# A change to a kernel

A Trainium2 kernel in raw Bass. Each change is traced through the code before it is run; then its result is given, and at the end why.

## The inputs

From the reference program:

~~~python
kernel_name = 'mk_xattn_ffn_d2_seqx_r4_66ac8f'
~~~

The reference program's inputs, by name, type and shape:

~~~text
x: float32 [2, 1024, 256]
ctx_1024: float32 [2, 64, 256]
L0_xattn_W_q: float32 [256, 256]
L0_xattn_W_k: float32 [256, 256]
L0_xattn_W_v: float32 [256, 256]
L0_xattn_W_fc: float32 [256, 256]
L0_ffn_gate_w: float32 [8, 256]
L0_ffn_experts_gate_up: float32 [8, 704, 256]
L0_ffn_experts_down: float32 [8, 256, 352]
L0_ffn_shared_gate_w: float32 [704, 256]
L0_ffn_shared_up_w: float32 [704, 256]
L0_ffn_shared_down_w: float32 [256, 704]
L0_ffn_shared_expert_gate_w: float32 [1, 256]
L1_xattn_Wq: float32 [256, 256]
L1_xattn_bq: float32 [256]
L1_xattn_Wk: float32 [256, 256]
L1_xattn_bk: float32 [256]
L1_xattn_Wv: float32 [256, 256]
L1_xattn_bv: float32 [256]
L1_xattn_Wo: float32 [256, 256]
L1_xattn_bo: float32 [256]
L1_ffn_Wr: float32 [8, 256]
L1_ffn_A: float32 [8, 64, 256]
L1_ffn_Bw: float32 [8, 256, 64]
~~~

## The kernel

This version passes the check below. Parts that the changes do not touch are left out, as marked.

~~~python
import concourse.bass as bass
from concourse import mybir
from contextlib import ExitStack
F32 = mybir.dt.float32
I32 = mybir.dt.int32
ALU = mybir.AluOpType
ACT = mybir.ActivationFunctionType
AX = mybir.AxisListType
ds = bass.ds
P = 128
B, S, D = 2, 1024, 256
NT = B * S // P
TB = NT // B
KD = D // P
UT = 2
UN = UT * P
NU = NT // UT
H, DH, SK = 16, 16, 64
HH = H // 2
E, I = 8, 352
KI = 3
IR = [P, P, I - 2 * P]
SI = 704
KS = 6
# ... lines 25 to 30 stand in the diff
R = 64
KR = E * R // P
EPS = 1e-5
SCALE = DH ** -0.5
def wait(engine, sem, value):
    if isinstance(value, int) and value <= 0:
        return
    engine.wait_ge(sem, value)
# ... lines 39 to 52 left out
class LayerNorm:
    def __init__(self, nc, ctx, name, mem):
        self.nc, self.mem = nc, mem
# ... lines 56 to 62 left out
    def stats(self, dve, x, i, b, first=None):
# ... lines 64 to 73 left out
        nc.vector.tensor_scalar(m["nmean"][:, b, :], m["mv"][:, b, :, 0], -1.0, None, ALU.mult).then_inc(self.var_ready, 1)
        nc.vector.tensor_scalar(m["var"][:, b, :], m["mv"][:, b, :, 1], EPS, None, ALU.add).then_inc(self.var_ready, 1)
    def rstd(self, pool, i, b):
# ... lines 77 to 81 left out
        nc.gpsimd.tensor_tensor(m["shift"][:, b, :], m["nmean"][:, b, :], m["rstd"][:, b, :], ALU.mult).then_inc(self.rstd_ready, 1)
# ... lines 83 to 90 left out
class KeysValues:
    def __init__(self, nc, ctx, name, mem, banks, wk, wv, w_here, w_count, bk, bv, kb, vb,
                 first=False):
        sem = lambda n: ctx.enter_context(nc.semaphore(f"{name}_{n}"))
        self.kT_ready, self.kT_sb, self.v_ready, self.vb_zero, self.done = (
            sem("kT_ready"), sem("kT_sb"), sem("v_ready"), sem("vb_zero"), sem("kv_done"))
        self.nc, self.mem, self.wk, self.wv, self.w_here, self.w_count = nc, mem, wk, wv, w_here, w_count
# ... lines 98 to 104 stand in the diff
        pe.wait_ge(self.w_here, self.w_count)
        for hf in range(KD):
            for k in range(KD):
                last = nc.tensor.matmul(self.psK[:, hf, :], self.wk[:, k, hf * P:(hf + 1) * P], mem["ctxT"][:, k, :],
# ... lines 109 to 128 left out
    def scalar(self, act):
        nc = self.nc
        act.wait_ge(self.kT_ready, 1)
        for hf in range(KD):
            if self.bk is None:
                nc.scalar.activation(self.mem["kT"][:, hf, :], self.psK[:, hf, :], ACT.Copy).then_inc(self.kT_sb, 1)
# ... lines 135 to 137 left out
    def keys(self, dve):
        nc = self.nc
        for b in range(B):
            nc.vector.memset(self.vb[b][:, :, :], 0.0).then_inc(self.vb_zero, 1)
        dve.wait_ge(self.kT_sb, KD)
        for b in range(B):
            for hf in range(KD):
                nc.vector.tensor_tensor(
                    self.kb[b][:, hf, :].rearrange("p (h k) -> p h k", h=HH),
                    self.mem["kT"][:, hf, b * SK:(b + 1) * SK].unsqueeze(1).to_broadcast([P, HH, SK]),
                    self.mem["head_of_row"][:, :].unsqueeze(2).to_broadcast([P, HH, SK]), ALU.mult).then_inc(self.done, 1)
    def values(self, dve):
        nc = self.nc
        dve.wait_ge(self.vb_zero, B)
        dve.wait_ge(self.v_ready, 1)
        for b in range(B):
            for h2 in range(2):
                rows = slice(h2 * SK, (h2 + 1) * SK)
# ... lines 156 to 176 stand in the diff
    kb, vb = kv.kb, kv.vb
    def other_work(engine_name, n):
        if tail is not None and n in tail[engine_name]:
            tail[engine_name][n]()
    def program(engine, name, steps, before, after):
        def unit(i, b, first, last):
            prev = None if first and b == 0 else ((i, 0) if b else (i - 1, 1))
            prev2 = None if first else (i - 1, b)
            nxt = None if last and b == 1 else ((i, 1) if b == 0 else (i + 1, 0))
            nxt2 = None if last else (i + 1, b)
            for s in range(4):
                steps(i, b, s, prev, prev2, nxt, nxt2)
                if last:
                    other_work(name, 4 * b + s)
        before()
        over_units(engine, unit)
        after()
    with nc.Block() as block:
        if loads is not None:
            @block.sync
            def _(sp):
                loads(sp)
        @block.tensor
        def _(pe):
# ... lines 201 to 207 stand in the diff
                                                   mem["ident"][:, :])
                last.then_inc(xt_ready, 1)
# ... lines 210 to 216 stand in the diff
                                                start=(k == 0), stop=(k == KD - 1))
                last.then_inc(q_ready, 1)
            def scores(i, b, s):
                u = 2 * i + b
                t, hf = s // 2, s % 2
                wait(pe, qT_ready, KD * u + KD)
                wait(pe, sub_done, 4 * u + s - 1)
                nc.tensor.matmul(psS[s % 2][:, :], qT[:, b, hf, t * P:(t + 1) * P], kb[b][:, hf, :],
# ... lines 225 to 269 stand in the diff
                pe.wait_ge(w_here, w_count)
# ... lines 271 to 283 stand in the diff
            def normalise(i, b):
                wait(act, xt_ready, 2 * i + b - 1)
                ln.normalise(act, x, i, b)
            def copy_xT(i, b):
# ... lines 288 to 290 left out
                nc.scalar.activation(xT[:, b, :, :], psXT[:, :, :], ACT.Copy).then_inc(xT_ready, 1)
            def copy_q(i, b):
                u = 2 * i + b
                wait(act, q_ready, u + 1)
                wait(act, s_ready, 4 * u - 4)
                for hf in range(KD):
                    if bq is None:
                        nc.scalar.activation(qT[:, b, hf, :], psQ[:, hf, :], ACT.Copy).then_inc(qT_ready, 1)
                    else:
                        nc.scalar.activation(qT[:, b, hf, :], psQ[:, hf, :], ACT.Identity,
                                             bias=bq[:, hf:hf + 1]).then_inc(qT_ready, 1)
            def exps(i, b, s):
                wait(act, sub_done, 4 * (2 * i + b) + s + 1)
                nc.scalar.activation(pw[:, s, :], pw[:, s, :], ACT.Exp, scale=SCALE).then_inc(exp_done, 1)
            def copy_pT(i, b, s):
# ... lines 306 to 343 stand in the diff
            heads = lambda a: a.rearrange("p (h k) -> p h k", h=HH)
            def shift(i, b, s):
                u = 2 * i + b
                mx = mem["mx"][:, s % 2, :]
                wait(dve, s_ready, 4 * u + s + 1)
                nc.vector.tensor_reduce(mx, heads(psS[s % 2][:, :]), AX.X, ALU.max).then_inc(max_done, 1)
                wait(dve, max_done, 4 * u + s + 1)
# ... lines 351 to 365 stand in the diff
                nc.vector.tensor_tensor(rows, psW[:, :, :], rows, ALU.add).then_inc(resid_done, 1)
            def add_experts(i, b):
                u = 2 * i + b
                if combine is not None:
                    wait(dve, y_here[b], 64 * i + 64)
                    for j in range(2):
                        for t in range(UT):
                            rows = x[:, ds(tile0(i, b) + t, 1), :].squeeze(1)
                            nc.vector.scalar_tensor_tensor(rows, mem["yg"][:, b, t, j, :],
                                                           combine["w"][:, j, ds(tile0(i, b) + t, 1)], rows,
                                                           ALU.mult, ALU.add).then_inc((y1_added, y2_added)[j], 1)
                        wait(dve, (y1_added, y2_added)[j], UT * u + UT)
# ... lines 378 to 393 stand in the diff
                if x_here is not None:
                    dve.wait_ge(*x_here[0])
                add_experts(0, 0)
                ln.stats(dve, x, 0, 0)
                if combine is None:
                    kv.keys(dve)
                kv.values(dve)
                add_experts(0, 1)
                ln.stats(dve, x, 0, 1)
# ... lines 403 to 411 stand in the diff
        @block.gpsimd
        def _(pool):
            def gather(i, b, n):
                wait(pool, y2_added, UT * (2 * i + b - 1))
                t, j = n // 2, n % 2
                tl = tile0(i, b) + t
# ... lines 418 to 438 stand in the diff
                    add_bias(*nxt)
            def before():
                kv.gpsimd(pool)
                if combine is not None:
# ... lines 443 to 446 left out
                if bo is not None:
                    add_bias(0, 0)
                ln.rstd(pool, 0, 1)
# ... lines 450 to 459 stand in the diff
                    for b in range(B):
                        prev = None if i + b == 0 else ((i, 0) if b else (i - 1, 1))
                        nxt = None if (i, b) == (pairs - 1, 1) else ((i, 1) if b == 0 else (i + 1, 0))
                        nxt2 = (i + 1, b) if i + 1 < pairs else None
                        nxt3 = (i + 1, 1) if b == 0 else (i + 2, 0)
                        for s in range(4):
                            steps(i, b, s, prev, None, nxt, nxt2)
                            if i == pairs - 1:
# ... lines 468 to 474 stand in the diff
    def link(ins):
        nonlocal n
        n += 1
        ins.then_inc(sem, 1)
        dve.wait_ge(sem, n)
    wide = lambda a: a.unsqueeze(len(shape) - 1).to_broadcast(shape)
    v = nc.vector
    for src, top, hot in ((p, top1, hot1), (rest, top2, hot2)):
        link(v.tensor_reduce(top, src, AX.X, ALU.max))
        link(v.tensor_tensor(key, src, wide(top), ALU.is_equal))
        link(v.tensor_tensor(key, key, rev, ALU.mult))
        link(v.tensor_reduce(kmax, key, AX.X, ALU.max))
# ... lines 487 to 490 left out
def xattn_ffn_kernel(nc, x_in, ctxT_in, wq0, wk0, wv0, wo0, gate_in, egu_in, edown_in, sgate_in, sup_in, sdown_in,
                     wq1, bq1, wk1, bk1, wv1, bv1, wo1, bo1, wr_in, a_in, bw_in, out):
    ctx = ExitStack()
    with ctx:
        def sb(name, shape, dt=F32):
            return ctx.enter_context(nc.sbuf_tensor(name, shape, dt))
        def sem(name):
            return ctx.enter_context(nc.semaphore(name))
        psum = [ctx.enter_context(nc.psum_tensor(f"bank{n}", [P, 512], F32)) for n in range(8)]
        xg_dram = nc.dram_tensor("expert_rows_in", [SLOTS, D], F32, kind="Internal").ap()
        yg_dram = nc.dram_tensor("expert_rows_out", [SLOTS, D], F32, kind="Internal").ap()
        x = sb("x", [P, NT, D])
        xn2 = sb("xn2", [P, NT, D])
        mem = {
            "ident": sb("ident", [P, P]), "ones_row": sb("ones_row", [1, P]),
            "head_of_row": sb("head_of_row", [P, HH]), "ctxT": sb("ctxT", [P, KD, B * SK]), "ctx2": sb("ctx2", [P, KD, B, P]),
            "kT": sb("kT", [P, KD, B * SK]),
# ... lines 508 to 515 stand in the diff
        mem["oT"] = big[:, 0:1024].rearrange("p (b k n) -> p b k n", b=2, k=KD)
        mem["yg"] = big[:, 1024:3072].rearrange("p (b t j n) -> p b t j n", b=2, t=UT, j=2)
        wq = [sb("wq", [P, KD, D])] * 2
        wo = [sb("wo", [P, KD, D])] * 2
        wk = sb("wk", [P, KD, D])
# ... lines 521 to 527 stand in the diff
        bo_all = sb("bo_all", [P, D])
        gw = sb("gw", [P, KD, E + 1])
        egu = sb("egu", [P, KD, E * 2 * I])
        edn = sb("edn", [P, KI, E * D])
        sgu = sb("sgu", [P, 2, KD, SI])
        sdn = sb("sdn", [P, KS, D])
        x_first, x_rest, kv0_in, attn0_in, attn1_in, router_in, shared_in, expert_in, ffn1_in = (
            sem("x_first"), sem("x_rest"), sem("kv0_in"), sem("attn0_in"), sem("attn1_in"), sem("router_in"), sem("shared_in"), sem("expert_in"), sem("ffn1_in"))
        made, zero_made, rows_zeroed = sem("made"), sem("zero_made"), sem("rows_zeroed")
        split = lambda a: a.rearrange("(k p) n -> p k n", p=P)
        with nc.Block() as block:
            @block.sync
            def _(sp):
# ... lines 541 to 544 left out
                sp.dma_start(wo[0][:, :, :], split(wo0)).then_inc(attn0_in, 16)
# ... lines 546 to 558 left out
            def _(pool):
                nc.gpsimd.memset(mem["ident"][:, :], 0.0).then_inc(made, 1)
# ... lines 561 to 564 left out
                nc.gpsimd.affine_select(out=mem["head_of_row"][:, :], in_=mem["head_of_row"][:, :], compare_op=ALU.is_ge,
                                        fill=0.0, base=0, pattern=[[-DH, HH]], channel_multiplier=1).then_inc(made, 1)
                pool.wait_ge(made, 6)
                nc.gpsimd.affine_select(out=mem["head_of_row"][:, :], in_=mem["head_of_row"][:, :], compare_op=ALU.is_ge,
                                        fill=0.0, base=DH - 1, pattern=[[DH, HH]], channel_multiplier=-1).then_inc(made, 1)
                pool.wait_ge(made, 7)
        def load_ffn0(sp):
# ... lines 572 to 577 left out
            sp.dma_start(xg_dram.rearrange("(c p) d -> p c d", p=P),
                         zeros[:, :].unsqueeze(1).to_broadcast([P, NB, D])).then_inc(rows_zeroed, 16)
# ... lines 580 to 588 left out
        xt_ready, xT_ready, lg_ready = sem("r_xt_ready"), sem("r_xT_ready"), sem("r_lg_ready")
# ... lines 590 to 596 left out
        before = sb("before", [P, P])
# ... lines 598 to 606 left out
        cst, rt, ex_done, masked, ranked, routed, scattered = (
            sem("cst"), sem("rt"), sem("ex_done"), sem("masked"), sem("ranked"), sem("routed"), sem("scattered"))
        g_ready, u_ready, silu_done, h_done, d_ready, sh_added = (
            sem("sh_g_ready"), sem("sh_u_ready"), sem("sh_silu_done"), sem("sh_h_done"), sem("sh_d_ready"), sem("sh_added"))
        u_copied = sem("sh_u_copied")
# ... lines 612 to 622 left out
        bx_in, bt_ready, bT_done, bg_ready, bu_ready, bsilu, bh_done, bht_ready, bhT_done, by_ready, by_done, by_out = (
            [sem(f"bx_in{c}") for c in range(2)], sem("bt_ready"), sem("bT_done"), sem("bg_ready"), sem("bu_ready"),
            sem("bsilu"), sem("bh_done"), sem("bht_ready"), sem("bhT_done"), sem("by_ready"), sem("by_done"),
            [sem(f"by_out{c}") for c in range(2)])
# ... lines 627 to 635 left out
                last = nc.tensor.transpose(psum[0][:, k * P:(k + 1) * P], xg[:, c, k * P:(k + 1) * P], mem["ident"][:, :])
            last.then_inc(bt_ready, 1)
        def copy_rows(i, c):
# ... lines 639 to 641 left out
            nc.scalar.activation(xgT[:, c, :, :], psum[0][:, 0:D].rearrange("p (k n) -> p k n", k=KD), ACT.Copy).then_inc(bT_done, 1)
        with nc.Block() as block:
# ... lines 644 to 656 left out
            def _(pool):
                nc.gpsimd.iota(rev[:, :], [[-1, E]], base=E, channel_multiplier=0, allow_small_or_imprecise_dtypes=True).then_inc(cst, 1)
# ... lines 659 to 661 left out
                nc.gpsimd.memset(before[:, :], 1.0).then_inc(cst, 1)
# ... lines 663 to 666 left out
                def hidden(n):
                    rows = SR[n % KS]
                    wait(pool, silu_done, n + 1)
                    wait(pool, u_copied, n + 1)
                    nc.gpsimd.tensor_tensor(hT[0:rows, n // KS, n % KS, :], up_s[0:rows, n % 2, :],
                                            act_s[0:rows, n % 2, :], ALU.mult).then_inc(h_done, 1)
# ... lines 673 to 687 left out
            def _(act):
                def normalise(n):
                    ln.normalise(act, x, n // 2, n % 2, UT * n, xn2[:, UT * n:UT * n + UT, :])
                def copy(n):
                    wait(act, xt_ready, n + 1)
                    nc.scalar.activation(xn2T[:, :, n * UN:(n + 1) * UN],
                                         psum[4 + n % 2][:, :].rearrange("p (k n) -> p k n", k=KD), ACT.Copy).then_inc(xT_ready, 1)
                def silu(n):
                    rows = SR[n % KS]
                    wait(act, g_ready, n + 1)
                    wait(act, h_done, n - 1)
                    nc.scalar.activation(act_s[0:rows, n % 2, :], psum[n % 2][0:rows, :], ACT.Silu).then_inc(silu_done, 1)
                def copy_up(n):
                    rows = SR[n % KS]
                    wait(act, u_ready, n + 1)
                    nc.scalar.activation(up_s[0:rows, n % 2, :], psum[2 + n % 2][0:rows, :], ACT.Copy).then_inc(u_copied, 1)
                for n in range(2):
                    normalise(n)
                for n in range(2 * KS):
# ... lines 707 to 712 left out
                    if n == KS:
                        act.wait_ge(rt, 2)
                        nc.scalar.activation(hot["p"][:, :, :], hot["p"][:, :, :], ACT.Exp).then_inc(ex_done, 1)
                        nc.scalar.activation(col["sg"][:, :], lg[:, :, E], ACT.Exp, scale=-1.0).then_inc(ex_done, 1)
# ... lines 717 to 720 left out
            def _(pe):
# ... lines 722 to 737 left out
                def up(n):
                    g, j = n // KS, n % KS
                    rows = SR[j]
# ... lines 741 to 791 left out
            def _(dve):
# ... lines 793 to 796 left out
                def link(ins):
                    nonlocal n
                    n += 1
                    ins.then_inc(rt, 1)
                    dve.wait_ge(rt, n)
# ... lines 802 to 815 left out
                v.tensor_tensor(hot["mask"][:, :, :], hot["hot1"][:, :, :], hot["hot2"][:, :, :], ALU.add).then_inc(masked, 1)
# ... lines 817 to 836 left out
                def hidden(n):
                    rows = SR[n % KS]
# ... lines 839 to 841 left out
                    v.tensor_tensor(hT[0:rows, n // KS % 2, n % KS, :], psum[2 + n % 2][0:rows, :],
                                    act_s[0:rows, n % 2, :], ALU.mult).then_inc(h_done, 1)
                def add(g):
                    for t in range(4):
                        wait(dve, d_ready, 4 * g + 2 * (t // 2) + 2)
                        rows = x[:, 4 * g + t, :]
                        v.scalar_tensor_tensor(rows, psum[4 + t // 2][:, (t % 2) * D:(t % 2 + 1) * D],
                                               col["sg"][:, 4 * g + t:4 * g + t + 1], rows, ALU.mult, ALU.add).then_inc(sh_added, 1)
# ... lines 850 to 856 left out
        with nc.Block() as block:
# ... lines 858 to 874 left out
            def _(pe):
                pe.wait_ge(expert_in, 48)
                def half(i, c, w, bank, done, taken, e):
# ... lines 878 to 883 left out
                    last.then_inc(done, 1)
# ... lines 885 to 889 left out
                        last = nc.tensor.transpose(psum[5][0:IR[k], k * P:(k + 1) * P], hh[:, c, k * P:k * P + IR[k]], mem["ident"][:, :])
# ... lines 891 to 931 left out
            def _(act):
# ... lines 933 to 937 left out
                def copy_h(i, c):
# ... lines 939 to 942 left out
                    nc.scalar.activation(hgT[0:IR[2], c, 2, :], psum[5][0:IR[2], 2 * P:3 * P], ACT.Copy).then_inc(bhT_done, 1)
# ... lines 944 to 958 left out
            def _(dve):
                def hidden(i, c):
# ... lines 961 to 964 left out
                    nc.vector.tensor_tensor(hh[:, c, :], psum[3 + c][:, 0:I], hg[:, c, :], ALU.mult).then_inc(bh_done, 1)
                def take_y(i, c):
# ... lines 967 to 970 left out
                    nc.vector.tensor_copy(yy[:, c, :], psum[6][:, 0:D]).then_inc(by_done, 1)
# ... lines 972 to 987 left out
        fa = space(KR * D).rearrange("p (k n) -> p k n", k=KR)
        fb = space(KR * D).rearrange("p (k n) -> p k n", k=KR)
        fbg = space(B * KR * D).rearrange("p (b k n) -> p b k n", b=B, k=KR)
        wb = space(B * KD * D).rearrange("p (b k n) -> p b k n", b=B, k=KD)
        xcol = space(B * KD * P).rearrange("p (b k n) -> p b k n", b=B, k=KD)
        fo = space(2 * UT * D).rearrange("p (b t n) -> p b t n", b=2, t=UT)
        fs = space(2 * UT * D).rearrange("p (b t n) -> p b t n", b=2, t=UT)
        row = space(B * D).rearrange("p (b n) -> p b n", b=B)
        wr = sb("wr", [P, KD, E])
        gt = {n: sb("gt_" + n, [P, B, E]) for n in ("p", "key", "hot1", "rest", "hot2", "gate")}
        gc = {n: sb("gc_" + n, [P, B]) for n in ("top1", "top2", "kmax", "d", "e", "den", "inv", "nmean", "var", "rstd", "shift")}
        gcol = sb("gcol", [P, B, KR])
        g_stats, g_mv = sb("g_stats", [1, B, 6]), sb("g_mv", [1, B, 2])
        f_row, f_rstd, f_rowT, f_col, f_lg, f_g, f_exp, f_gcol, f_scaled, f_w, f_wb, f_sum = (
            sem(n) for n in ("f_row", "f_rstd", "f_rowT", "f_col", "f_lg", "f_g", "f_exp", "f_gcol", "f_scaled", "f_w",
                             "f_wb", "f_sum"))
        v = nc.vector
        links = 0
        def link(ins):
            nonlocal links
            links += 1
            ins.then_inc(f_sum, 1)
            nc.vector.wait_ge(f_sum, links)
        def row_stats():
            for b in range(B):
                link(v.bn_stats(g_stats[:, b, :], x[0:1, TB * b, :]))
            for b in range(B):
                link(v.bn_aggr(g_mv[:, b, :], g_stats[:, b, :]))
            link(v.tensor_scalar(gc["nmean"][0:1, :], g_mv[:, :, 0], -1.0, None, ALU.mult))
            v.tensor_scalar(gc["var"][0:1, :], g_mv[:, :, 1], EPS, None, ALU.add).then_inc(f_row, 1)
        def row_rstd():
            nc.gpsimd.wait_ge(f_row, 1)
            nc.gpsimd.tensor_tensor(gc["rstd"][0:1, :], gc["var"][0:1, :], mem["mhalf"][0:1, :], ALU.pow).then_inc(f_rstd, 1)
            nc.gpsimd.wait_ge(f_rstd, 1)
            nc.gpsimd.tensor_tensor(gc["shift"][0:1, :], gc["nmean"][0:1, :], gc["rstd"][0:1, :], ALU.mult).then_inc(f_rstd, 1)
        def row_norm():
            nc.vector.wait_ge(f_rstd, 2)
            for b in range(B):
                v.tensor_scalar(row[0:1, b, :], x[0:1, TB * b, :], gc["rstd"][0:1, b:b + 1], gc["shift"][0:1, b:b + 1],
                                ALU.mult, ALU.add).then_inc(f_row, 1)
        def row_columns():
            nc.tensor.wait_ge(f_row, 1 + B)
            for b in range(B):
                for k in range(KD):
                    last = nc.tensor.matmul(psum[0][:, b * KD + k:b * KD + k + 1], row[0:1, b, k * P:(k + 1) * P],
                                            mem["ones_row"][0:1, 0:1], start=True, stop=True)
            last.then_inc(f_rowT, 1)
        def spread_columns():
            nc.vector.wait_ge(f_rowT, 1)
            for b in range(B):
                for k in range(KD):
                    v.tensor_copy(xcol[:, b, k, :], psum[0][:, b * KD + k:b * KD + k + 1].to_broadcast([P, P])).then_inc(f_col, 1)
        def row_logits():
            nc.tensor.wait_ge(f_col, B * KD)
            nc.tensor.wait_ge(ffn1_in, 48)
            for b in range(B):
                for k in range(KD):
                    last = nc.tensor.matmul(psum[1][:, b * E:(b + 1) * E], xcol[:, b, k, :], wr[:, k, :],
                                            start=(k == 0), stop=(k == KD - 1))
            last.then_inc(f_lg, 1)
        def choose():
            nonlocal links
            nc.vector.wait_ge(f_lg, 1)
            link(v.tensor_copy(gt["p"][:, :, :], psum[1][:, 0:B * E].rearrange("p (b e) -> p b e", b=B)))
            links = top_two(nc, nc.vector, f_sum, links, gt["p"][:, :, :], rev[:, :].unsqueeze(1).to_broadcast([P, B, E]),
                            (gt["key"][:, :, :], gc["top1"][:, :], gt["hot1"][:, :, :], gt["rest"][:, :, :],
                             gc["top2"][:, :], gt["hot2"][:, :, :], gc["kmax"][:, :]), [P, B, E], -1e30)
            v.tensor_tensor(gc["d"][:, :], gc["top2"][:, :], gc["top1"][:, :], ALU.subtract).then_inc(f_g, 1)
        def gate_exp():
            nc.scalar.wait_ge(f_g, 1)
            nc.scalar.activation(gc["e"][:, :], gc["d"][:, :], ACT.Exp).then_inc(f_exp, 1)
        def gates():
            nc.vector.wait_ge(f_exp, 1)
            link(v.tensor_scalar(gc["den"][:, :], gc["e"][:, :], 1.0, None, ALU.add))
            link(v.reciprocal(gc["inv"][:, :], gc["den"][:, :]))
            wide = lambda a: a.unsqueeze(2).to_broadcast([P, B, E])
            link(v.tensor_tensor(gt["gate"][:, :, :], gt["hot2"][:, :, :], wide(gc["e"][:, :]), ALU.mult))
            link(v.tensor_tensor(gt["gate"][:, :, :], gt["gate"][:, :, :], gt["hot1"][:, :, :], ALU.add))
            link(v.tensor_tensor(gt["gate"][:, :, :], gt["gate"][:, :, :], wide(gc["inv"][:, :]), ALU.mult))
            for b in range(B):
                pairs = gt["gate"][:, b, :].rearrange("p (k q) -> p k q", q=2)
                for q in range(2):
                    v.tensor_copy(gcol[q * R:(q + 1) * R, b, :], pairs[q * R:(q + 1) * R, :, q]).then_inc(f_gcol, 1)
            nc.vector.wait_ge(f_gcol, 2 * B)
            nc.vector.wait_ge(ffn1_in, 48)
            for b in range(B):
                for k in range(KR):
                    v.tensor_scalar(fbg[:, b, k, :], fb[:, k, :], gcol[:, b, k:k + 1], None, ALU.mult).then_inc(f_scaled, 1)
        def batch_matrix(b):
            nc.tensor.wait_ge(f_scaled, (b + 1) * KR)
            for m in range(KD):
                for k in range(KR):
                    last = nc.tensor.matmul(psum[4 + b][:, m * D:(m + 1) * D], fa[:, k, m * P:(m + 1) * P],
                                            fbg[:, b, k, :], start=(k == 0), stop=(k == KR - 1))
            last.then_inc(f_w, 1)
        def keep_matrix(b):
            nc.scalar.wait_ge(f_w, b + 1)
            nc.scalar.activation(wb[:, b, :, :], psum[4 + b][:, :].rearrange("p (k n) -> p k n", k=KD),
                                 ACT.Copy).then_inc(f_wb, 1)
        def load_ffn1(sp):
            sp.dma_start(wr[:, :, :], split(wr_in)).then_inc(ffn1_in, 16)
            sp.dma_start(fa, a_in.rearrange("(k p) n -> p k n", p=P)).then_inc(ffn1_in, 16)
            sp.dma_start(fb, bw_in.rearrange("(k p) n -> p k n", p=P)).then_inc(ffn1_in, 16)
        kv1 = KeysValues(nc, ctx, "kv1", mem, psum[4:6], wk, wv, attn1_in, 16 * 8, bcol[:, 1, :], bvrow, kb, vb)
        attention(nc, ctx, "attn1", mem, psum, x, wq[1], wo[1], kv1, bcol[:, 0, :], bo_all, attn1_in, 16 * 8,
                  loads=load_ffn1, combine={"w": wtop, "slot": slot, "y": yg_dram},
                  tail={"tensor": {2: row_columns, 4: row_logits, 8: lambda: batch_matrix(0)},
                        "vector": {0: row_stats, 1: row_norm, 3: spread_columns, 5: choose, 8: gates},
                        "gpsimd": {0: row_rstd},
                        "scalar": {6: gate_exp, 8: lambda: keep_matrix(0)}})
        ln3 = LayerNorm(nc, ctx, "ln3", mem)
        f_xt, f_xT, f_y, f_added, f_summed = sem("f_xt"), sem("f_xT"), sem("f_y"), sem("f_added"), sem("f_summed")
        f_store = [sem(f"f_store{b}") for b in range(2)]
        out_t = out.rearrange("(t p) n -> p t n", p=P)
        with nc.Block() as block:
# ... lines 1103 to 1111 left out
            def _(pool):
                def add_norm(i, b):
                    wait(pool, ln3.xn_ready, UT * (2 * i + b) + UT)
                    wait(pool, f_added, 2 * i + b - 1)
                    nc.gpsimd.tensor_tensor(fs[:, b, :, :], mem["xn"][:, b, :, :], x[:, ds(tile0(i, b), UT), :],
                                            ALU.add).then_inc(f_summed, 1)
# ... lines 1118 to 1124 left out
            def _(pe):
# ... lines 1126 to 1146 left out
                pe.wait_ge(f_wb, B)
# ... lines 1148 to 1155 left out
            def _(act):
                def copy(i, b):
# ... lines 1158 to 1160 left out
                    nc.scalar.activation(xTv[:, b, :, :], psum[b][:, :].rearrange("p (k n) -> p k n", k=KD),
                                         ACT.Copy).then_inc(f_xT, 1)
# ... lines 1163 to 1180 left out
            def _(dve):
                def back(i, b, later):
# ... lines 1183 to 1187 left out
                    v.tensor_tensor(fo[:, b, :, :], psum[2 + b][:, :].rearrange("p (t n) -> p t n", t=UT),
                                    fs[:, b, :, :], ALU.add).then_inc(f_added, 1)
# ... lines 1190 to 1236 left out
~~~

## The check

Each version is built for the chip and then run in the instruction-level simulator with its race detector on. The run must end, and the outputs must be finite and agree with the reference within bounds. A version can fail by a data race, a semaphore race, a deadlock, NaN or inf, wrong values, a read of memory that it has not written, or a refusal by the build. The simulator fills memory that was never written with NaN and refuses most reads of bytes that still belong to an earlier tile. The race detector takes semaphore waits and drains, with what follows from them, as order. Queue order serves between TensorE's matmuls and transposes, except in the row-tile case below; on another engine it does not order a compute instruction's write after an earlier compute instruction's read, whatever the distance. It also counts as data races, when nothing orders them, two engines on one PSUM bank and 32-partition quadrant, reads included; two matmuls from different row tiles of one tiling mode into one bank and quadrant; and two Pool instructions in which different Q7 cores both read or both write the same 16 partitions, the cores being counted from each operand's start partition. A wait on an engine's compute instruction covers its earlier compute instructions. Most reads of SBUF or PSUM bytes last written under another tensor's name are refused, padding included.

## Change 1, to the kernel above

~~~diff
--- before.py
+++ after.py
@@ -25,6 +25,7 @@
 SR = [P] * 5 + [SI - 5 * P]
 SG = 512
 NP = H // 2
+VC = 2 * DH + 2
 NB = (2 * NT * P + E * (P - 1)) // P
 NE = NB + 1
 SLOTS = NB * P
@@ -98,7 +99,7 @@
         self.bk, self.bv, self.kb, self.vb = bk, bv, kb, vb
         self.psK = banks[0][:, :].rearrange("p (h n) -> p h n", h=KD)[:, :, 0:B * SK]
         self.psV = banks[1][:, :].rearrange("p (b n) -> p b n", b=B)
-        self.all = 2 * B + B * KD
+        self.all = 2 * 2 * B + B * KD
         self.doubled = sem("doubled") if first else None
     def tensor(self, pe):
         nc, mem = self.nc, self.mem
@@ -156,21 +157,23 @@
                 at = slice(h2 * DH, (h2 + 1) * DH)
                 src = self.psV[rows, b, :].rearrange("p (j c) -> p j c", j=NP)
                 nc.vector.tensor_copy(self.vb[b][rows, :, at], src[:, :, at]).then_inc(self.done, 1)
+                nc.vector.memset(self.vb[b][rows, :, 2 * DH + h2:2 * DH + h2 + 1], 1.0).then_inc(self.done, 1)
 def attention(nc, ctx, name, mem, psum, x, wq, wo, kv, bq, bo, w_here, w_count, x_here=None, loads=None, combine=None,
               tail=None):
     sem = lambda n: ctx.enter_context(nc.semaphore(f"{name}_{n}"))
     ln = LayerNorm(nc, ctx, name, mem)
     xt_ready, xT_ready, q_ready, qT_ready = sem("xt_ready"), sem("xT_ready"), sem("q_ready"), sem("qT_ready")
     s_ready, max_done, sub_done, exp_done = sem("s_ready"), sem("max_done"), sem("sub_done"), sem("exp_done")
-    sum_done, inv_ready, pn_ready = sem("sum_done"), sem("inv_ready"), sem("pn_ready")
-    t_ready, pT_ready, av_ready, oT_ready = sem("t_ready"), sem("pT_ready"), sem("av_ready"), sem("oT_ready")
+    t_ready, pT_ready, av_ready, inv_ready = sem("t_ready"), sem("pT_ready"), sem("av_ready"), sem("inv_ready")
+    on_ready, ot_ready, oT_ready = sem("on_ready"), sem("ot_ready"), sem("oT_ready")
     wo_ready, resid_done, bias_done = sem("wo_ready"), sem("resid_done"), sem("bias_done")
     y1_added, y2_added, y_here = sem("y1_added"), sem("y2_added"), [sem(f"y_here{b}") for b in range(2)]
     psXT = psum[0][:, :].rearrange("p (k n) -> p k n", k=KD)
     psQ = psum[1][:, :].rearrange("p (k n) -> p k n", k=KD)
     psS = [psum[2], psum[3]]
     psT = [psum[4], psum[5]]
-    psO = psum[6][:, :].rearrange("p (k n) -> p k n", k=KD)
+    psO = psum[6][:, 0:NP * VC].rearrange("p (j n) -> p j n", j=NP)
+    psOT = [psum[1], psum[0]]
     psW = psum[7][:, :].rearrange("p (t n) -> p t n", t=UT)
     xn, xT, qT, pw, pT, oT = mem["xn"], mem["xT"], mem["qT"], mem["pw"], mem["pT"], mem["oT"]
     pairs = NU // 2
@@ -201,7 +204,7 @@
             def transpose_x(i, b):
                 u = 2 * i + b
                 wait(pe, ln.xn_ready, UT * u + UT)
-                wait(pe, xT_ready, u)
+                wait(pe, oT_ready, 2 * u - 4)
                 for t in range(UT):
                     for k in range(KD):
                         last = nc.tensor.transpose(psXT[:, k, t * P:(t + 1) * P], xn[:, b, t, k * P:(k + 1) * P],
@@ -210,7 +213,7 @@
             def project_q(i, b):
                 u = 2 * i + b
                 wait(pe, xT_ready, u + 1)
-                wait(pe, qT_ready, KD * u)
+                wait(pe, oT_ready, 2 * u - 3)
                 for hf in range(KD):
                     for k in range(KD):
                         last = nc.tensor.matmul(psQ[:, hf, :], wq[:, k, hf * P:(hf + 1) * P], xT[:, b, k, :],
@@ -225,45 +228,55 @@
                                  start=True, stop=True).then_inc(s_ready, 1)
             def transpose_p(i, b, s):
                 u = 2 * i + b
-                wait(pe, pn_ready, 4 * u + s + 1)
+                wait(pe, exp_done, 4 * u + s + 1)
                 wait(pe, pT_ready, 4 * u + s - 1)
                 for j in range(4):
                     last = nc.tensor.transpose(psT[s % 2][:, j * P:(j + 1) * P], pw[:, s, j * P:(j + 1) * P],
                                                mem["ident"][:, :])
                 last.then_inc(t_ready, 1)
-            def values(i, b):
+            def values(i, b, t):
                 u = 2 * i + b
-                wait(pe, pT_ready, 4 * u + 4)
-                wait(pe, oT_ready, u)
+                wait(pe, pT_ready, 4 * u + 2 * t + 2)
+                wait(pe, on_ready, 2 * u + t)
+                for j in range(NP):
+                    last = nc.tensor.matmul(psO[:, j, :], pT[:, b, j, t * P:(t + 1) * P], vb[b][:, j, :],
+                                            start=True, stop=True)
+                last.then_inc(av_ready, 1)
+            def transpose_o(i, b, t):
+                wait(pe, on_ready, 2 * (2 * i + b) + t + 1)
                 for k in range(KD):
-                    for j in range(4):
-                        last = nc.tensor.matmul(psO[32 * j:32 * j + 32, k, :], vb[b][:, 4 * k + j, :],
-                                                pT[:, b, 4 * k + j, :], start=True, stop=True,
-                                                tile_position=(0, 32 * j))
-                last.then_inc(av_ready, 1)
-            def project_o(i, b):
+                    last = nc.tensor.transpose(psOT[t][:, k * P:(k + 1) * P], mem["osb"][:, t, k * P:(k + 1) * P],
+                                               mem["ident"][:, :])
+                last.then_inc(ot_ready, 1)
+            def project_o(i, b, t):
                 u = 2 * i + b
-                wait(pe, oT_ready, u + 1)
+                wait(pe, oT_ready, 2 * u + t + 1)
                 wait(pe, resid_done, u)
-                for t in range(UT):
-                    for k in range(KD):
-                        last = nc.tensor.matmul(psW[:, t, :], oT[:, b, k, t * P:(t + 1) * P], wo[:, k, :],
-                                                start=(k == 0), stop=(k == KD - 1))
+                for k in range(KD):
+                    last = nc.tensor.matmul(psW[:, t, :], oT[:, b, k, t * P:(t + 1) * P], wo[:, k, :],
+                                            start=(k == 0), stop=(k == KD - 1))
                 last.then_inc(wo_ready, 1)
             def steps(i, b, s, prev, prev2, nxt, nxt2):
+                if s == 3 and nxt:
+                    project_q(*nxt)
                 scores(i, b, s)
-                if s == 3:
-                    transpose_p(i, b, 0)
+                if s >= 2:
+                    transpose_p(i, b, s - 2)
                 elif prev:
-                    transpose_p(*prev, s + 1)
+                    transpose_p(*prev, s + 2)
                 if s == 0 and prev2:
-                    project_o(*prev2)
+                    project_o(*prev2, 1)
+                if s == 0 and prev:
+                    values(*prev, 0)
+                if s == 1 and prev:
+                    transpose_o(*prev, 0)
                 if s == 1 and nxt:
                     transpose_x(*nxt)
-                if s == 2 and nxt:
-                    project_q(*nxt)
+                if s == 2 and prev:
+                    project_o(*prev, 0)
+                    values(*prev, 1)
                 if s == 3 and prev:
-                    values(*prev)
+                    transpose_o(*prev, 1)
             def before():
                 kv.tensor(pe)
                 transpose_x(0, 0)
@@ -271,13 +284,16 @@
                 project_q(0, 0)
                 pe.wait_ge(kv.done, kv.all)
             def after():
-                project_o(pairs - 1, 0)
-                transpose_p(pairs - 1, 1, 1)
+                project_o(pairs - 1, 0, 1)
                 transpose_p(pairs - 1, 1, 2)
+                values(pairs - 1, 1, 0)
                 transpose_p(pairs - 1, 1, 3)
-                values(pairs - 1, 1)
+                transpose_o(pairs - 1, 1, 0)
+                values(pairs - 1, 1, 1)
                 other_work("tensor", 8)
-                project_o(pairs - 1, 1)
+                project_o(pairs - 1, 1, 0)
+                transpose_o(pairs - 1, 1, 1)
+                project_o(pairs - 1, 1, 1)
             program(pe, "tensor", steps, before, after)
         @block.scalar
         def _(act):
@@ -306,38 +322,39 @@
                 u = 2 * i + b
                 t, hf = s // 2, s % 2
                 wait(act, t_ready, 4 * u + s + 1)
-                wait(act, av_ready, u - 1)
                 nc.scalar.activation(pT[:, b, hf * 4:(hf + 1) * 4, t * P:(t + 1) * P],
                                      psT[s % 2][:, :].rearrange("p (j n) -> p j n", j=4), ACT.Copy).then_inc(pT_ready, 1)
-            def copy_o(i, b):
-                u = 2 * i + b
-                wait(act, av_ready, u + 1)
-                wait(act, wo_ready, u - 1)
-                nc.scalar.activation(oT[:, b, :, :], psO[:, :, :], ACT.Copy).then_inc(oT_ready, 1)
+            def copy_o(i, b, t):
+                wait(act, ot_ready, 2 * (2 * i + b) + t + 1)
+                nc.scalar.activation(oT[:, b, :, t * P:(t + 1) * P],
+                                     psOT[t][:, 0:D].rearrange("p (k n) -> p k n", k=KD), ACT.Copy).then_inc(oT_ready, 1)
             def steps(i, b, s, prev, prev2, nxt, nxt2):
-                if s == 3:
-                    copy_pT(i, b, 0)
+                if s == 3 and nxt:
+                    copy_q(*nxt)
+                if s >= 2:
+                    copy_pT(i, b, s - 2)
                 elif prev:
-                    copy_pT(*prev, s + 1)
+                    copy_pT(*prev, s + 2)
+                if s == 1 and prev:
+                    copy_o(*prev, 0)
                 if s == 1 and nxt:
                     copy_xT(*nxt)
                 if s == 3 and prev:
-                    copy_o(*prev)
+                    copy_o(*prev, 1)
                 exps(i, b, s)
                 if s == 0 and nxt:
                     normalise(*nxt)
-                if s == 2 and nxt:
-                    copy_q(*nxt)
             def before():
                 kv.scalar(act)
                 normalise(0, 0)
                 copy_xT(0, 0)
                 copy_q(0, 0)
             def after():
-                for s in (1, 2, 3):
+                for s in (2, 3):
                     copy_pT(pairs - 1, 1, s)
-                copy_o(pairs - 1, 1)
+                copy_o(pairs - 1, 1, 0)
                 other_work("scalar", 8)
+                copy_o(pairs - 1, 1, 1)
             program(act, "scalar", steps, before, after)
         @block.vector
         def _(dve):
@@ -351,15 +368,18 @@
                 wait(dve, t_ready, 4 * u + s - 3)
                 nc.vector.tensor_tensor(heads(pw[:, s, :]), heads(psS[s % 2][:, :]),
                                         mx.unsqueeze(2).to_broadcast([P, HH, SK]), ALU.subtract).then_inc(sub_done, 1)
-            def weight_sums(i, b, s):
-                n = 4 * (2 * i + b) + s
-                wait(dve, exp_done, n + 1)
-                nc.vector.tensor_reduce(mem["wsum"][:, s, :], heads(pw[:, s, :]), AX.X, ALU.add).then_inc(sum_done, 1)
-                wait(dve, sum_done, n + 1)
-                nc.vector.reciprocal(mem["winv"][:, s, :], mem["wsum"][:, s, :]).then_inc(inv_ready, 1)
+            def divide(i, b, t):
+                n = 2 * (2 * i + b) + t
+                wait(dve, av_ready, n + 1)
+                nc.vector.reciprocal(mem["winv"][:, t, :, :], psO[:, :, 2 * DH:VC]).then_inc(inv_ready, 1)
+                wait(dve, inv_ready, n + 1)
+                nc.vector.tensor_tensor(mem["osb"][:, t, :].rearrange("p (j q d) -> p j q d", j=NP, q=2),
+                                        psO[:, :, 0:2 * DH].rearrange("p j (q d) -> p j q d", q=2),
+                                        mem["winv"][:, t, :, :].unsqueeze(3).to_broadcast([P, NP, 2, DH]),
+                                        ALU.mult).then_inc(on_ready, 1)
             def residual(i, b):
                 u = 2 * i + b
-                wait(dve, wo_ready, u + 1)
+                wait(dve, wo_ready, 2 * u + 2)
                 if bo is not None:
                     wait(dve, bias_done, UT * u + UT)
                 rows = x[:, ds(tile0(i, b), UT), :]
@@ -378,16 +398,16 @@
                     ln.carry_wait(1)
             def steps(i, b, s, prev, prev2, nxt, nxt2):
                 shift(i, b, s)
-                if s >= 1:
-                    weight_sums(i, b, s - 1)
-                elif prev:
-                    weight_sums(*prev, 3)
+                if s == 0 and prev:
+                    divide(*prev, 0)
                 if s == 1 and prev2:
                     residual(*prev2)
                 if s == 1 and nxt2:
                     add_experts(*nxt2)
                 if s == 2 and nxt2:
                     ln.stats(dve, x, *nxt2)
+                if s == 2 and prev:
+                    divide(*prev, 1)
             def before():
                 if combine is not None:
                     kv.keys(dve)
@@ -403,9 +423,10 @@
                 if x_here is not None:
                     dve.wait_ge(*x_here[1])
             def after():
-                weight_sums(pairs - 1, 1, 3)
+                residual(pairs - 1, 0)
+                divide(pairs - 1, 1, 0)
                 other_work("vector", 8)
-                residual(pairs - 1, 0)
+                divide(pairs - 1, 1, 1)
                 residual(pairs - 1, 1)
                 dve.wait_ge(resid_done, NU)
             program(dve, "vector", steps, before, after)
@@ -418,21 +439,12 @@
                 pool.indirect_dma_start(mem["yg"][:, b, t, j, :], None, combine["y"][:, :],
                                         bass.IndirectOffsetOnAxis(ap=combine["slot"][:, j, tl:tl + 1], axis=0),
                                         bounds_check=SLOTS - 1).then_inc(y_here[b], 16)
-            def normalise_weights(i, b, s):
-                wait(pool, inv_ready, 4 * (2 * i + b) + s + 1)
-                view = pw[:, s, :].rearrange("p (h k) -> p h k", h=HH)
-                nc.gpsimd.tensor_tensor(view, view, mem["winv"][:, s, :].unsqueeze(2).to_broadcast([P, HH, SK]),
-                                        ALU.mult).then_inc(pn_ready, 1)
             def add_bias(i, b):
                 wait(pool, ln.xn_ready, UT * (2 * i + b) + UT)
                 for t in range(UT):
                     rows = x[:, ds(tile0(i, b) + t, 1), :].squeeze(1)
                     nc.gpsimd.tensor_tensor(rows, rows, bo[:, :], ALU.add).then_inc(bias_done, 1)
             def steps(i, b, s, prev, prev2, nxt, nxt2):
-                if s >= 1:
-                    normalise_weights(i, b, s - 1)
-                elif prev:
-                    normalise_weights(*prev, 3)
                 if s == 3 and nxt2:
                     ln.rstd(pool, *nxt2)
                 if s == 1 and nxt and bo is not None:
@@ -450,10 +462,8 @@
                 if combine is not None:
                     for n in range(4):
                         gather(1, 0, n)
-            def after():
-                normalise_weights(pairs - 1, 1, 3)
             if combine is None:
-                program(pool, "gpsimd", steps, before, after)
+                program(pool, "gpsimd", steps, before, lambda: None)
             else:
                 before()
                 for i in range(pairs):
@@ -468,7 +478,6 @@
                                 other_work("gpsimd", 4 * b + s)
                             if nxt3[0] < pairs:
                                 gather(*nxt3, s)
-                after()
 def top_two(nc, dve, sem, base, p, rev, work, shape, low):
     key, top1, hot1, rest, top2, hot2, kmax = work
     n = base
@@ -508,8 +517,8 @@
             "stats": sb("stats", [P, 2, UT, 6]), "mv": sb("mv", [P, 2, UT, 2]), "var": sb("var", [P, 2, UT]),
             "rstd": sb("rstd", [P, 2, UT]), "nmean": sb("nmean", [P, 2, UT]), "shift": sb("shift", [P, 2, UT]), "carry": sb("carry", [P, 2]), "mhalf": sb("mhalf", [P, UT]),
             "xn": sb("xn", [P, 2, UT, D]), "xT": sb("xT", [P, 2, KD, UN]), "qT": sb("qT", [P, 2, KD, UN]),
-            "mx": sb("mx", [P, 2, HH]), "pw": sb("pw", [P, 4, 512]), "wsum": sb("wsum", [P, 4, HH]),
-            "winv": sb("winv", [P, 4, HH]),
+            "mx": sb("mx", [P, 2, HH]), "pw": sb("pw", [P, 4, 512]),
+            "winv": sb("winv", [P, UT, NP, 2]), "osb": sb("osb", [P, UT, D]),
         }
         big = sb("big", [P, 13 * 512])
         mem["pT"] = xn2[:, :, :].rearrange("p (b j) n -> p b j n", b=2)
@@ -521,7 +530,7 @@
         wv = sb("wv", [P, KD, D])
         kvb = sb("kvb", [P, 8 * 512])
         kb = [kvb[:, b * 1024:(b + 1) * 1024].rearrange("p (h n) -> p h n", h=KD) for b in range(B)]
-        vb = [kvb[:, 2048 + b * 256:2048 + (b + 1) * 256].rearrange("p (j n) -> p j n", j=NP) for b in range(B)]
+        vb = [kvb[:, 2048 + b * NP * VC:2048 + (b + 1) * NP * VC].rearrange("p (j n) -> p j n", j=NP) for b in range(B)]
         bcol = sb("bcol", [P, 2, KD])
         bvrow = sb("bvrow", [1, D])
         zeros = sb("zeros", [P, D])
~~~

### Trace

1. The hunks, in order.
- `VC = 34`. `self.all` goes from 2B+B·KD to 4B+B·KD. `values` of `KeysValues` gains a ones memset in `vb` columns 32 and 33.
- `attention` drops `sum_done` and `pn_ready`, and adds `on_ready` and `ot_ready`. `psO` becomes bank 6, [P,8,34]. `psOT = [psum[1], psum[0]]` is new.
- `transpose_x` and `project_q` now wait on `oT_ready`.
- PE: `transpose_p` waits `exp_done`; `values`, `transpose_o` and `project_o` run per t; `steps` is reordered, with `project_q` moving from s=2 to s=3.
- ACT: `copy_pT` loses its `av_ready` wait; `copy_o` runs per t and loses its `wo_ready` wait; `copy_q` moves to s=3.
- DVE: `weight_sums` gives way to `divide`; `residual` waits 2u+2.
- Pool: `normalise_weights` goes.
- Memory: `wsum` goes, `winv` is reshaped, `osb` is new, and the `vb` stride becomes 272.

2. Do the `vb` sizes and the `done` count fit? `vb` ends at 2048+2·272 = 2592 of 4096. `keys` gives 4 increments of `done`; `values` gives 2·2·2 = 8. The sum 12 equals `self.all` = 8+4. Column 32+h2 gets 1.0 only in the rows of h2, and the zero memset is waited through `dve.wait_ge(self.vb_zero, B)`. Columns 32 and 33 are therefore written, and each row sum covers one head.

3. Is `pT` still protected without `wait(act, av_ready, u - 1)`? `copy_pT(u,0)` waits `t_ready` 4u+1, from `transpose_p(u,0)` in unit u, s=2. `values(u-2,1)` was issued in unit u-1, s=2, so that wait covers it. For u=2 the two places are unit 2 and unit 1. Closed.

4. Bank 6, `osb` and `winv`. `values(u,t)` waits `on_ready` 2u+t, which is the divide before it. `divide` waits `av_ready` 2u+t+1, and those matmuls follow `transpose_o(u-1,t)` on PE, so `osb` is free. The multiply that last read `winv[t]` is covered by the same chain, and `inv_ready` n+1 separates reciprocal from multiply. Each DVE instruction has at most one PSUM tensor input, and `osb` is written before `transpose_o` reads it. Closed.

5. Banks 0 and 1 inside the attention itself.
- `transpose_x(v)` runs in unit v-1, s=1. The last bank 0 user is `transpose_o(v-3,1)`, copied at `oT_ready` 2v-4, which is the value waited for.
- `transpose_o(v-3,1)` in unit v-2, s=3 follows `project_q(v-1)`, whose `xT_ready` wait covers `copy_xT(v-1)`.
- `project_q(v)` waits 2v-3, which is `copy_o(v-2,0)`.
- `transpose_o(v-1,0)` follows `scores(v,0)`, which waited for `copy_q(v)`.

For v=1 and v=2 the values are non-positive or 1, and the earlier copies are covered by `project_q` and `scores`. These uses are ordered.

6. `oT` and `psW`. `copy_o(u,t)` waits a transpose of unit u+1, later than `project_o(u-2,t)`. `project_o(u,0)` waits `resid_done` u, and `residual(u)` waits both halves. Closed.

7. Does the new order deadlock? In unit u, `divide(u-1,0)` needs `values(u-1,0)` at s=0, which needs `copy_pT(u-1,1)` from the preceding unit. `project_o(u-1,0)` at s=2 needs `residual(u-2)` at DVE s=1, which needs `project_o(u-2,1)` at PE s=0. No cycle appears. In `after`, `batch_matrix(0)` needs `gates`, which DVE issues before `divide(pairs-1,1,1)`. No cycle there either.

8. Who else uses banks 0 and 1 during the block? In attn1 the tail runs `{2: row_columns, 4: row_logits, ...}` on PE through `other_work(name, 4 * b + s)` in the last pair. `row_columns` writes `psum[0][:, 0:4]`; `row_logits` writes `psum[1][:, 0:16]`. Their DVE readers are `spread_columns` at 3 and `choose` at 5.

9. Take the last pair, b=0, as unit u=6 (NU=8, pairs=4). PE at s=1 issues `transpose_x(3,1)` into bank 0. At s=2 it issues `scores`, `transpose_p(u,0)`, `project_o(u-1,0)`, `values(u-1,1)` and then `row_columns`. Is ACT's `copy_xT(3,1)` finished before `row_columns` overwrites columns 0 to 3? The s=2 waits are `qT_ready` 14 (already met at s=0), `sub_done` 25, `exp_done` 25, `pT_ready` up to 24, `oT_ready` 11, `resid_done` 5 and `on_ready` 11. ACT at s=1 runs `copy_pT(u-1,3)`, `copy_o(u-1,0)`, `copy_xT(3,1)`, `exps(u,1)`. `pT_ready` 24 and `oT_ready` 11 come before `copy_xT`; `exp_done` 25 is `exps(u,0)`, earlier still. `f_row` 3 comes from DVE and Pool row statistics. The `xT_ready` wait now sits in `project_q` at s=3, after `row_columns`. Nothing orders that read and write.

10. The next step of the same unit: PE at s=3 issues `project_q`, `scores`, `transpose_p(u,1)` and `transpose_o(u-1,1)`, which writes `psOT[1] = psum[0]`, columns 0 to 255. DVE reads `psum[0]` columns 0 to 3 in `spread_columns`, after `shift(u,3)`. Does `transpose_o` wait for it? Its wait is `on_ready` 2·5+2 = 12, from `divide(u-1,1)` at DVE s=2, before `spread_columns`. `f_col` is waited only at `row_logits`, tail index 4. DVE cannot even pass `shift(u,3)` until `scores(u,3)`, so the transpose can land first or during the read. This too is unordered on bank 0.

11. Bank 1 repeats it. At b=1, s=1, `transpose_o(u-1,0)` writes `psum[1]` columns 0 to 255 after `row_logits`. `choose` on DVE reads `psum[1][:, 0:16]` after `shift(u,1)`, and the transpose waits only `on_ready` from the `divide` at s=0. The Trainium skill's PSUM page says two engines on one bank and quadrant must be semaphore-guarded, and that the hardware does not arbitrate.

12. Ranking. Units inside the attention are well ordered, the counts agree and no cycle shows. The tail borrows banks 0 and 1, which `psOT` now also uses in the final units, and the moved `project_q` takes away the wait that covered `copy_xT`. The first unordered pair is `row_columns` against `copy_xT(3,1)`; `transpose_o` against `spread_columns` follows. Wrong router columns may result as well, but the missing order holds on every schedule, so a data race on PSUM bank 0 is expected.

Verdict before the run: it fails with a data race (chance of passing: 3 in 100).

### Result

The version failed with a data race.

~~~text
PsumBankConflict: PSUM bank conflict (core 0): PE WRITE(bank0) and the earlier Activation READ(bank0) both use PSUM bank 0, partitions 0-31, and nothing orders them: the earlier instruction is Activation instruction #444 and engine PE is only synchronized with Activation instructions through #443.
Prior Instruction I-3845 : ACT Activation wait:S[attn1_q_ready]>=6 out=[dt.float32@xT_set+512:[[1024, 128], [1, 512]]] in=[dt.float32@bank0_set:[[512, 128], [1, 512]], 0, 1, 0] func=ActivationFunctionType.Copy  update:S[attn1_xT_ready]++1
Current Instruction I-3441 :  PE Matmult wait:S[f_row]>=3 out=[dt.float32@bank0_set:[[512, 128], [1, 1]]] in=[dt.float32@ones_row_set:[[128, 1], [1, 1]], dt.float32@egu_set+7680:[[11264, 1], [1, 128]]] start_tensor_calc=True stop_tensor_calc=True tile_size=(32, 128) tile_position=(0, 0) 
~~~

## Trying a fix

Steps 8 and 9 found this. The PE write I-3441 (`f_row` >= 3) is `row_columns`; the Activation read I-3845, instruction #444, is `copy_xT(3,1)`, while PE is synchronized only through #443. Steps 10 and 11 name the same slip in banks 0 and 1. A repair can use a bank whose own waits order the tail: bank 6.

~~~diff
--- before.py
+++ after.py
@@ -1039,5 +1039,5 @@
             for b in range(B):
                 for k in range(KD):
-                    last = nc.tensor.matmul(psum[0][:, b * KD + k:b * KD + k + 1], row[0:1, b, k * P:(k + 1) * P],
+                    last = nc.tensor.matmul(psum[6][:, 320 + b * KD + k:320 + b * KD + k + 1], row[0:1, b, k * P:(k + 1) * P],
                                             mem["ones_row"][0:1, 0:1], start=True, stop=True)
             last.then_inc(f_rowT, 1)
@@ -1046,5 +1046,5 @@
             for b in range(B):
                 for k in range(KD):
-                    v.tensor_copy(xcol[:, b, k, :], psum[0][:, b * KD + k:b * KD + k + 1].to_broadcast([P, P])).then_inc(f_col, 1)
+                    v.tensor_copy(xcol[:, b, k, :], psum[6][:, 320 + b * KD + k:320 + b * KD + k + 1].to_broadcast([P, P])).then_inc(f_col, 1)
         def row_logits():
             nc.tensor.wait_ge(f_col, B * KD)
@@ -1052,5 +1052,5 @@
             for b in range(B):
                 for k in range(KD):
-                    last = nc.tensor.matmul(psum[1][:, b * E:(b + 1) * E], xcol[:, b, k, :], wr[:, k, :],
+                    last = nc.tensor.matmul(psum[6][:, 384 + b * E:384 + (b + 1) * E], xcol[:, b, k, :], wr[:, k, :],
                                             start=(k == 0), stop=(k == KD - 1))
             last.then_inc(f_lg, 1)
@@ -1058,5 +1058,5 @@
             nonlocal links
             nc.vector.wait_ge(f_lg, 1)
-            link(v.tensor_copy(gt["p"][:, :, :], psum[1][:, 0:B * E].rearrange("p (b e) -> p b e", b=B)))
+            link(v.tensor_copy(gt["p"][:, :, :], psum[6][:, 384:384 + B * E].rearrange("p (b e) -> p b e", b=B)))
             links = top_two(nc, nc.vector, f_sum, links, gt["p"][:, :, :], rev[:, :].unsqueeze(1).to_broadcast([P, B, E]),
                             (gt["key"][:, :, :], gc["top1"][:, :], gt["hot1"][:, :, :], gt["rest"][:, :, :],
@@ -1101,6 +1101,6 @@
         attention(nc, ctx, "attn1", mem, psum, x, wq[1], wo[1], kv1, bcol[:, 0, :], bo_all, attn1_in, 16 * 8,
                   loads=load_ffn1, combine={"w": wtop, "slot": slot, "y": yg_dram},
-                  tail={"tensor": {2: row_columns, 4: row_logits, 8: lambda: batch_matrix(0)},
-                        "vector": {0: row_stats, 1: row_norm, 3: spread_columns, 5: choose, 8: gates},
+                  tail={"tensor": {1: row_columns, 3: row_logits, 8: lambda: batch_matrix(0)},
+                        "vector": {0: row_stats, 1: row_norm, 3: spread_columns, 4: choose, 8: gates},
                         "gpsimd": {0: row_rstd},
                         "scalar": {6: gate_exp, 8: lambda: keep_matrix(0)}})
~~~

Only PE and DVE use bank 6, and `psO` ends at column 272. `f_row` 3 follows `divide(5,0)`; `divide(5,1)` puts `values(5,1)` before `spread_columns`; `f_col` holds `row_logits`; `divide(6,0)` precedes `choose`, and `resid_done` 6 holds `values(6,1)` until after it. Columns outlive the later `start=True`, which clears bits only. The earlier tail slots form no cycle. The risk is the one-row matmul beside full-row ones in one bank, or a hidden second fault; passing is likely. Chance of passing: 85 in 100.

The patched version passed the check.

The run confirms that the tail works from bank 6's spare columns; it was not run on a chip. The patch cures the fault: `f_row`, `f_col` and `resid_done`, with the `av_ready` waits of `divide`, order that bank, and banks 0 and 1 are left to the attention. PE now waits for `f_row` and `f_col` one step earlier. Another bank is not the only possible repair: waits added for the three pairs of steps 9 to 11 could order banks 0 and 1 as well. All four borrowed accesses moved, and no hunk was tested alone.

## Why change 1 failed

Before the change `project_q(*nxt)` stood at s=2, ahead of the tail call, and its `wait(pe, xT_ready, u + 1)` covered the copy out of bank 0.

The deciding rule, that two engines on one bank and quadrant need a semaphore, is in the check and in the Trainium skill's PSUM page. That page reports an error and wrong data on a collision, so a chip is exposed when the two overlap; not run.

The trace in hindsight. Steps 8 and 9 decided it, and they hold: the message names exactly step 9's pair. Steps 10 and 11 name two further pairs, which the failing run did not reach; the code supports both as printed. The patched version has neither, because the tail no longer uses banks 0 and 1.

Step 7's finding of no cycle was not tested to the end by the failing run, which stopped in the last pair of attn1. The patched version ended, but with three tail calls one step earlier. Placing the tail in the last pair rests on `over_units`, which is left out; the reported operands agree with it.

To carry over. When a change moves an instruction with its waits to a later step, or gives a PSUM bank a new use, list every borrower of that bank, tail callbacks included, and check what still orders each pair of accesses by two engines, counting any wait that the moved instruction had been supplying.
